# A change to a kernel

A Trainium2 kernel in raw Bass. Each change is traced through the code before it is run; then its result is given, and at the end why.

## The inputs

From the reference program:

~~~python
kernel_name = 'mk_conv_seq_d2_conv_nchw128_r4_8f1e76'
~~~

The reference program's inputs, by name, type and shape:

~~~text
x: float32 [8, 32, 32, 32]
L0_conv_ln1_g: float32 [32]
L0_conv_ln1_b: float32 [32]
L0_conv_scale: float32 [1]
L0_conv_q1: float32 [32, 32, 1, 1]
L0_conv_q3: float32 [32, 32, 3, 3]
L0_conv_k1: float32 [32, 32, 1, 1]
L0_conv_k3: float32 [32, 32, 3, 3]
L0_conv_v1: float32 [32, 32, 1, 1]
L0_conv_v3: float32 [32, 32, 3, 3]
L0_conv_o_w: float32 [32, 32, 1, 1]
L0_conv_ln2_g: float32 [32]
L0_conv_ln2_b: float32 [32]
L0_conv_g1: float32 [64, 32, 1, 1]
L0_conv_g3: float32 [64, 64, 3, 3]
L0_conv_i1: float32 [64, 32, 1, 1]
L0_conv_i3: float32 [64, 64, 3, 3]
L0_conv_r1: float32 [32, 64, 1, 1]
L1_conv_conv1_w: float32 [32, 32, 3, 3]
L1_conv_conv1_b: float32 [32]
L1_conv_conv2_w: float32 [32, 32, 3, 3]
L1_conv_conv2_b: float32 [32]
L1_conv_mask_w: float32 [32, 32, 3, 3]
L1_conv_mask_b: float32 [32]
L1_conv_q_w: float32 [32, 32, 1, 1]
L1_conv_q_b: float32 [32]
L1_conv_k_w: float32 [32, 32, 1, 1]
L1_conv_k_b: float32 [32]
L1_conv_v_w: float32 [32, 32, 1, 1]
L1_conv_v_b: float32 [32]
~~~

## The kernel

This version passes the check below. Parts that the changes do not touch are left out, as marked.

~~~python
from contextlib import ExitStack
import concourse.bass as bass
from concourse import mybir
F32 = mybir.dt.float32
BF16 = mybir.dt.bfloat16
ALU = mybir.AluOpType
ACT = mybir.ActivationFunctionType
AX = mybir.AxisListType
P = 128
B, C, H, W = 8, 32, 32, 32
PAIRS = B // 2
R = P // C
RH = H // R
BLK = RH * W
PW = W + 2
PLANE = (H + 2) * W
D = 4
EC = 64
# ... lines 19 to 21 left out
TH, TW = 4, 8
KH, KW = TH + 2, TW + 2
KEYS = KH * KW
TA, TB = RH // TH, W // TW
UNITS = 2 * TA * TB
UPB = UNITS // 2
KSLOT = 64
GI_BANKS = (1, 2, 0, 3)
K_EQ, K_HEAD, K_SELJ, K_AVG, K_ID, K_WIN = 0, 32, 160, 164, 292, 420
K_END = K_WIN + UPB * KEYS
V_BC1, V_BC2, V_BM, V_BQ, V_BK, V_BV, V_SCALE, V_LN, V_OW = 0, 1, 2, 3, 4, 5, 6, 7, 7 + 4 * W
V_END = V_OW + D * C
WD = W // D
SLOTS = D + 3
I_MEAN, I_SHIFT, I_MOMENT, I_WAIT, I_BLOCK_VAR, I_VAR, I_RSTD = range(7)
class Signal:
    def __init__(self, sem, per_pair, start):
        counts = [per_pair] * PAIRS if isinstance(per_pair, int) else per_pair
        self.sem, self.counts, self.start = sem, counts, start
# ... lines 41 to 43 left out
    def before(self, pair):
        return self.at(pair, 0)
    def done(self, pair):
        return self.at(pair, self.counts[pair])
def build(nc, x, shape_consts, vectors, w1_qkv, w3_qkv, w1_gi, w3_gi, conv_w, l1_qkv, r1_t, out):
    with ExitStack() as ctx:
        def sb(name, shape, dt=F32):
            return ctx.enter_context(nc.sbuf_tensor(name, shape, dt))
# ... lines 52 to 54 left out
        def signal(name, per_pair, start=0):
            signals.append(Signal(sem(name), per_pair, start))
            return signals[-1]
        ps = ctx.enter_context(nc.psum_tensor("ps", [P, 8, BANK], F32))
        kc = sb("kc", [P, K_END])
        vec = sb("vec", [P, V_END])
# ... lines 61 to 79 left out
        out_s = [sb(f"out_s_{n}", [P, 2, BLK]) for n in (1, 2)]
# ... lines 81 to 90 left out
        ln_s = [sb(f"ln_s_{n}", [P, 4, 2 * RH]) for n in (1, 2)]
        qk_t = sb("qk_t", [P, 2, BANK])
        v4 = sb("v4", [P, 2, BLK])
        sc_m = sb("sc_m", [P, 2 * D, C])
        sc_d = sb("sc_d", [P, 2 * D])
        sm = sb("sm", [P, 4, 2 * D])
        mix_p = sb("mix_p", [P, 2, D, C])
        mix_s = sb("mix_s", [P, 2, C])
        mix = sb("mix", [P, 2, R, C])
        gate = sb("gate", [P, 2, BANK])
        gi = sb("gi", [P, 2, BANK])
        hn = sb("hn", [P, 2, BLK])
        hc = sb("hc", [P, 2, BLK])
        st6 = sb("st6", [P, 2, 6])
        st = sb("st", [P, 2, 2])
        inorm_v = sb("inorm_v", [P, 7, 2])
        th = sb("th", [P, 2 * BLK])
        msk = [sb(f"msk_{n}", [P, 2 * BLK]) for n in (1, 2)]
        omm = [sb(f"omm_{n}", [P, 2 * BLK]) for n in (1, 2)]
        xm = sb("xm", [P, 2, RH + 2, PW])
# ... lines 111 to 117 stand in the diff
        out1 = sb("out1", [P, 2 * BLK])
        res = [sb(f"res_{n}", [P, 2 * BLK]) for n in (1, 2)]
        pv = sb("pv", [P, 2 * BLK])
        dif = sb("dif", [P, 2 * BLK])
        table_in = sb("table_in", [P, 1])
        busy = sb("busy", [P, BANK], BF16)
        s_consts, s_vec = sem("shape_consts_loaded"), sem("vectors_loaded")
        s_w_qkv, s_w_gi = sem("qkv_weights_loaded"), sem("gate_info_weights_loaded")
        s_diag, s_x0 = sem("other_weights_loaded"), sem("first_image_loaded")
        s_zero, s_zero_bd, s_late = sem("planes_cleared"), sem("weights_cleared"), sem("window_buffers_cleared")
        s_fold, s_wready = sem("folds_in_psum"), sem("constants_prepared")
        s_busy = sem("busy_operand_set")
        copies = [{"dve": [(3, r) for r in range(R)] + [(0, r) for r in range(R)],
                   "act": [(1, 3)] + [(2, r) for r in range(R)],
                   "dma": [(1, r) for r in range(3)]} for _ in range(PAIRS)]
        image_copies = {"dve": [(3, r) for r in range(R)] + [(0, r) for r in range(R)],
                        "act": [(1, r) for r in range(1, R)] + [(2, r) for r in range(R)],
                        "dma": [(1, 0)]}
        copies[1] = {"dve": [(3, r) for r in range(R)] + [(0, 0), (0, 1)],
                     "act": [(1, 2), (1, 3)] + [(2, r) for r in range(R)],
# ... lines 138 to 142 left out
        later = [0] + [1] * (PAIRS - 1)
# ... lines 144 to 146 left out
        first = [1] + [0] * (PAIRS - 1)
# ... lines 148 to 174 left out
        g_c1_sb = signal("conv1_in_sbuf", 1)
        g_in = signal("inorm_steps", 7)
        g_avg = signal("inorm_averages", 2, start=1)
        g_inr = signal("inorm_rstd", 1)
        g_act = signal("conv1_centered", 1, start=1)
        g_win = signal("weights_scaled", 2)
        g_sc = signal("act_scaled", 1)
        g_lr = signal("lrelu_done", 1, start=1)
        g_mk = signal("mask_in_psum", 1)
        g_c2 = signal("conv2_in_psum", 1, start=1)
        g_th = signal("tanh_done", 1)
        g_xm = signal("masked_steps", 2, start=1)
        g_halo = signal("halo_copied", 32)
        g_q = signal("q_in_psum", 1)
        g_k = signal("k_in_psum", 1)
        g_v = signal("v_in_psum", 1, start=1)
        g_q_sb = signal("q_in_sbuf", 1)
        g_k_sb = signal("k_in_sbuf", 2)
        g_v_sb = signal("v_in_sbuf", 2)
        g_s = signal("sims_in_psum", 2, start=1)
# ... lines 195 to 202 stand in the diff
        g_res = signal("residual_steps", 3, start=1)
        g_fin = signal("final_steps", 2, start=1)
        g_out = signal("out_stored", 16, start=1)
        block = ctx.enter_context(nc.Block())
        x_dram, out_dram = [t.rearrange("n p m -> p n m") for t in (x, out)]
        def is_first(pair):
            return pair == 0
        def conv1_bank(early):
            return 0 if early else 4
        def average_bank(early):
            return 2 if early else 5
        def mask_bank(early):
            return 3 if early else 6
        def conv2_bank(early):
            return 6 if early else 7
        def q_bank(early):
            return 0 if early else 4
        def sims_bank(early):
            return 2 if early else 5
        def values_banks(early):
            return (1, 0) if early else (7, 4)
        def flat(t):
            return t.rearrange("p i m -> p (i m)")
# ... lines 226 to 235 left out
        def slot_planes(pair, s, r, images=slice(0, 2)):
# ... lines 237 to 258 left out
        def _(sp):
            def load(dst, loaded, pair):
                sp.dma_start(flat(dst[:, :, :]).unsqueeze(1), x_dram[:, bass.ts(pair, 1), :])\
# ... lines 262 to 264 left out
            sp.dma_start(vec[:, :], vectors).then_inc(s_vec, 16)
# ... lines 266 to 292 left out
            def store(pair):
                sp.wait_ge(g_fin.sem, g_fin.done(pair))
                sp.dma_start(out_dram[:, bass.ts(pair, 1), :], flat(out_s[pair % 2][:, :, :]).unsqueeze(1))\
                  .then_inc(g_out.sem, 16)
# ... lines 297 to 309 left out
            def step(pair, norm):
                if norm:
                    load_norm(pair + 3)
                load_res(pair + 2)
                ln2_planes(pair + 1)
                halo(pair)
                if norm:
                    ln1_planes(pair + 3)
                else:
                    ln2_planes(pair + 2)
                store(pair)
            load_norm(1)
            sp.wait_ge(s_zero, Z_LN1)
            first_planes(0)
            first_planes(1)
            load_res(0)
            ln1_planes(1)
            load_norm(2)
            load_res(1)
            ln1_planes(2)
            step(0, True)
            step(PAIRS - 3, False)
            but_last, last = PAIRS - 2, PAIRS - 1
# ... lines 333 to 339 stand in the diff
            nc.gpsimd.memset(neg_half[:, :], -0.5).then_inc(s_zero, 1)
            nc.gpsimd.memset(ones[:, :], 1.0).then_inc(s_zero, 1)
            def clear(t, done=s_zero):
                nc.gpsimd.memset(t[:], 0.0).then_inc(done, 1)
            def first_rstd(i):
                g, rs, rows = g_im[i], g_im_rs[i], slice(RH * i, RH * i + RH)
                pool.wait_ge(g.sem, g.at(0, 5))
                nc.gpsimd.tensor_tensor(ln_s[0][:, 3, rows], ln_s[0][:, 2, rows], neg_half[:, rows], ALU.pow)\
                  .then_inc(rs.sem, 1)
            def rstd(n, pair):
                g, rs = g_ln[n], g_rs[n]
                pool.wait_ge(g.sem, g.at(pair, 5))
                nc.gpsimd.tensor_tensor(ln_s[n][:, 3, :], ln_s[n][:, 2, :], neg_half[:, :], ALU.pow)\
                  .then_inc(rs.sem, 1)
            def inorm_rstd(pair):
                pool.wait_ge(g_in.sem, g_in.at(pair, 7))
                nc.gpsimd.tensor_tensor(inorm_v[:, I_RSTD, :], inorm_v[:, I_VAR, :], neg_half[:, 0:2], ALU.pow)\
                  .then_inc(g_inr.sem, 1)
            def scaled_weights(pair):
                pool.wait_ge(g_inr.sem, g_inr.done(pair))
                pool.wait_ge(g_c2.sem, g_c2.before(pair))
# ... lines 361 to 365 left out
            def complement(pair):
                g = g_res
                pool.wait_ge(g_xm.sem, g_xm.at(pair, 1))
                if pair > 1:
                    pool.wait_ge(g_fin.sem, g_fin.done(pair - 2))
                nc.gpsimd.tensor_tensor(omm[pair % 2][:, :], ones[:, :], msk[pair % 2][:, :], ALU.subtract).then_inc(g.sem, 1)
            def residual(pair):
# ... lines 373 to 376 left out
                nc.gpsimd.tensor_tensor(dif[:, :], msk[pair % 2][:, :], out1[:, :], ALU.mult).then_inc(g.sem, 1)
                pool.wait_ge(g.sem, g.at(pair, 2))
                nc.gpsimd.tensor_tensor(res[pair % 2][:, :], dif[:, :], flat(x2[pair % 2][:, :, :]), ALU.add)\
                  .then_inc(g.sem, 1)
            def final(pair, behind):
                g = g_fin
                pool.wait_ge(g_pv_sb.sem, g_pv_sb.done(pair))
                pool.wait_ge(g_res.sem, g_res.done(behind))
                nc.gpsimd.tensor_tensor(dif[:, :], pv[:, :], omm[pair % 2][:, :], ALU.mult).then_inc(g.sem, 1)
                pool.wait_ge(g.sem, g.at(pair, 1))
                if pair > 1:
                    pool.wait_ge(g_out.sem, g_out.done(pair - 2))
                nc.gpsimd.tensor_tensor(flat(out_s[pair % 2][:, :, :]), dif[:, :], res[pair % 2][:, :], ALU.add)\
# ... lines 390 to 433 left out
            step(PAIRS - 3, False)
            but_last, last = PAIRS - 2, PAIRS - 1
# ... lines 436 to 444 left out
        def _(act):
# ... lines 446 to 461 left out
            def planes(name, src, dst, src_ready, reader, pair):
# ... lines 463 to 466 left out
                else:
                    act.wait_ge(reader.sem, reader.before(pair))
                    shift_copies(act_copy, src, dst, 1, (R - 1,))
                    shift_copies(act_copy, src, dst, 2, range(R)).then_inc(planes_by[name]["act"].sem, 1)
            def qk_t_evac(pair, i):
                act.wait_ge(g_qkt.sem, g_qkt.at(pair, i + 1))
                act.wait_ge(g_gram.sem, g_gram.before(pair))
                nc.scalar.activation(qk_t[:, i, :], ps[:, i, :], ACT.Copy).then_inc(g_qkt_sb.sem, 1)
            def v4_evac(pair):
                act.wait_ge(g_v4.sem, g_v4.done(pair))
                act.wait_ge(g_y.sem, g_y.before(pair))
                nc.scalar.activation(v4[:, :, :].rearrange("p i m -> p (i m)"), ps[:, 2, :], ACT.Copy)\
                  .then_inc(g_v4_sb.sem, 1)
            def load_exp_table():
                nc.scalar.activation(table_in[:, :], vec[:, V_SCALE:V_SCALE + 1], ACT.Exp)
# ... lines 482 to 484 left out
            def gelu(pair, i):
                act.wait_ge(g_i.sem, g_i.at(pair, 2 * i + 1))
                act.wait_ge(g_gi.sem, g_gi.before(pair))
# ... lines 488 to 495 left out
            def conv1_evac(pair, early=False):
                act.wait_ge(g_in.sem, g_in.at(pair, 1))
                act.wait_ge(g_act.sem, g_act.before(pair))
                nc.scalar.activation(hc[:, :, :].rearrange("p i m -> p (i m)"), ps[:, conv1_bank(early), :],
                                     ACT.Identity, bias=vec[:, V_BC1:V_BC1 + 1]).then_inc(g_c1_sb.sem, 1)
            def tanh_mask(pair, early=False):
                act.wait_ge(g_mk.sem, g_mk.done(pair))
                act.wait_ge(g_xm.sem, g_xm.before(pair))
                nc.scalar.activation(th[:, :], ps[:, mask_bank(early), :], ACT.Tanh, bias=half_bm[:, 0:1], scale=0.5)\
                  .then_inc(g_th.sem, 1)
            def out1_evac(pair, early=False):
                act.wait_ge(g_c2.sem, g_c2.done(pair))
                act.wait_ge(g_res.sem, g_res.before(pair))
                nc.scalar.activation(out1[:, :], ps[:, conv2_bank(early), :], ACT.Identity,
                                     bias=vec[:, V_BC2:V_BC2 + 1])\
                  .then_inc(g_o1.sem, 1)
            def q_evac(pair, early=False):
                act.wait_ge(g_q.sem, g_q.done(pair))
                act.wait_ge(g_s.sem, g_s.before(pair))
                nc.scalar.activation(q_rows[:, :, :].rearrange("p u m -> p (u m)"), ps[:, q_bank(early), :], ACT.Identity,
                                     bias=vec[:, V_BQ:V_BQ + 1]).then_inc(g_q_sb.sem, 1)
            def k_evac(pair, early=False):
                act.wait_ge(g_k.sem, g_k.done(pair))
                for i in range(2):
                    nc.scalar.activation(k_h[:, i, :, :].rearrange("p y x -> p (y x)"),
                                         ps[:, sims_bank(early) + i, 0:(RH + 2) * PW], ACT.Identity,
# ... lines 522 to 530 stand in the diff
                act.wait_ge(g_v.sem, g_v.before(pair))
                for ia in range(2 * TA):
                    i, a = ia // TA, ia % TA
                    for b in range(TB):
                        ins = nc.scalar.activation(
                            xw[:, TB * ia + b, :].rearrange("p (y x) -> p y x", x=KW),
                            xm[:, i, TH * a:TH * a + KH, TW * b:TW * b + KW], ACT.Copy)
                    ins.then_inc(g_xw.sem, 1)
            def window_exp(pair):
                for h in range(2):
                    act.wait_ge(g_sm.sem, g_sm.at(pair, 2 * h + 2))
                    pr = prob[:, UPB * h:UPB * h + UPB, 0:KEYS]
                    nc.scalar.activation(pr, pr, ACT.Exp).then_inc(g_we.sem, 1)
            def probs_t(pair, early=False):
# ... lines 545 to 551 stand in the diff
                                             ACT.Copy).then_inc(g_t_sb.sem, 1)
            def pv_evac(pair):
                act.wait_ge(g_pv.sem, g_pv.done(pair))
                act.wait_ge(g_fin.sem, g_fin.before(pair))
                nc.scalar.activation(pv[:, :], ps[:, 5, :], ACT.Identity, bias=vec[:, V_BV:V_BV + 1])\
                  .then_inc(g_pv_sb.sem, 1)
            def ln1_planes(pair):
                planes("ln1", ln1_out, sh_ln1, g_ln[0], g_v4, pair)
            def ln2_planes(pair):
                ln2_copies(pair, ([(1, R - 1)] if is_first(pair) else []) + [(2, r) for r in range(R)], done=True)
            def x2_planes(pair):
                planes("x2", x2[pair % 2], sh_x2, g_x2, g_c1, pair)
            def in_planes(pair):
                planes("in", act_c, sh_in, g_lr, g_c2, pair)
            def step(pair, norm):
                load_exp_table()
                if is_first(pair):
                    ln2_copies(1, [(2, r) for r in range(3)])
                else:
                    squares(1, pair + 1)
# ... lines 572 to 584 left out
                out1_evac(pair)
# ... lines 586 to 632 left out
            step(0, True)
            step(PAIRS - 3, False)
            but_last, last = PAIRS - 2, PAIRS - 1
            gelu(last, 0)
            conv1_evac(but_last)
            in_planes(but_last)
            gelu(last, 1)
            load_exp_table()
            x2_planes(last)
            tanh_mask(but_last)
            out1_evac(but_last)
            conv1_evac(last, True)
            q_evac(but_last)
            k_evac(but_last)
            in_planes(last)
            key_windows(but_last)
            window_exp(but_last)
            tanh_mask(last, True)
            v_evac(but_last)
            q_evac(last, True)
# ... lines 653 to 663 stand in the diff
                nc.vector.memset(t[:], 0.0).then_inc(s_zero_bd, 1)
            nc.vector.memset(ln1_out[:, :, :, :], 0.0).then_inc(s_zero_bd, 1)
            nc.vector.memset(busy[:, :], 1.0).then_inc(s_busy, 1)
            def folded_qkv():
                dve.wait_ge(s_fold, 1)
                qk_f = ps[:, 0, 0:12 * C].rearrange("p (d m y o) -> p d m y o", d=2, m=2, o=C)
                for d in range(2):
                    nc.vector.tensor_copy(w_qk[:, :, d, :, :].rearrange("p y m o -> p m y o"), qk_f[:, d])\
                      .then_inc(s_wready, 1)
                nc.vector.tensor_copy(w_v[:, :, :], ps[:, 2, 0:3 * C].rearrange("p (y o) -> p y o", o=C))\
                  .then_inc(s_wready, 1)
            def other_constants():
                dve.wait_ge(s_fold, 2)
                gi_f = ps[0:3 * C, 6, 0:6 * EC].rearrange("p (m y o) -> p m y o", m=2, o=EC)
                nc.vector.tensor_copy(w_gi[:, :, :, :].rearrange("p y m o -> p m y o"), gi_f).then_inc(s_wready, 1)
                nc.vector.reciprocal(inv_scale[:, :], vec[:, V_SCALE:V_SCALE + 1]).then_inc(s_wready, 1)
                nc.vector.tensor_scalar(half_bm[:, :], vec[:, V_BM:V_BM + 1], 0.5, None, ALU.mult)\
                  .then_inc(s_wready, 1)
                dve.wait_ge(s_consts, 16)
                nc.vector.tensor_copy(ident_bf[:, :], kc[:, K_ID:K_ID + P]).then_inc(s_wready, 1)
# ... lines 684 to 688 left out
            def ln_per_row(n, k):
                return ln_s[n][:, k, :].unsqueeze(2).broadcast_to([P, 2 * RH, W])
            def ln_per_col(k):
                return vec[:, V_LN + W * k:V_LN + W * k + W].unsqueeze(1).broadcast_to([P, 2 * RH, W])
            def first_per_row(k, i):
                return ln_s[0][:, k, RH * i:RH * i + RH].unsqueeze(2).broadcast_to([P, RH, W])
            def first_per_col(k):
                return vec[:, V_LN + W * k:V_LN + W * k + W].unsqueeze(1).broadcast_to([P, RH, W])
# ... lines 697 to 704 left out
            def first_var(i):
# ... lines 706 to 709 left out
                nc.vector.tensor_scalar(ln_s[0][:, 2, rows], ln_s[0][:, 1, rows], 1.0 / W, EPS, ALU.mult, ALU.add)\
# ... lines 711 to 744 left out
            def ln_var(n, pair):
# ... lines 746 to 749 left out
                nc.vector.tensor_scalar(ln_s[n][:, 2, :], ln_s[n][:, 1, :], 1.0 / W, EPS, ALU.mult, ALU.add)\
# ... lines 751 to 777 left out
            def planes_read(name, pair):
                for engine, g in planes_by[name].items():
                    if engine != "dve":
                        dve.wait_ge(g.sem, g.before(pair))
            def planes(name, src, dst, src_ready, reader, pair):
# ... lines 783 to 786 left out
                else:
                    dve.wait_ge(reader.sem, reader.before(pair))
# ... lines 789 to 798 left out
            def per_image(col):
                return sm[:, 3, col:col + 2].unsqueeze(2).broadcast_to([P, 2, D])
            def head_scores(pair):
                g = g_score
                dve.wait_ge(g_gram.sem, g_gram.done(pair))
                eq = kc[:, K_EQ:K_EQ + C].unsqueeze(1).broadcast_to([P, 2 * D, C])
# ... lines 805 to 817 left out
            def head_mix(pair):
# ... lines 819 to 826 left out
                for i in range(2):
                    p_b = sm[:, 0, D * i:D * i + D].unsqueeze(2).broadcast_to([P, D, C])
                    ow = vec[:, V_OW:V_OW + D * C].rearrange("p (e o) -> p e o", o=C)
# ... lines 830 to 835 left out
                sel = kc[:, K_SELJ:K_SELJ + R].unsqueeze(2).broadcast_to([P, R, C])
                for i in range(2):
                    mul = nc.vector.tensor_tensor(mix[:, i, :, :], sel,
                                                  mix_s[:, i, :].unsqueeze(1).broadcast_to([P, R, C]), ALU.mult)
                mul.then_inc(g.sem, 1)
            def ln2_center(pair):
                dve.wait_ge(g_y.sem, g_y.done(pair))
                dve.wait_ge(g_x.sem, g_x.done(pair))
                nc.vector.tensor_tensor(flat(x1[pair % 2][:, :, :]), ps[:, 3, :], flat(x_res[:, :, :]), ALU.add)\
# ... lines 845 to 858 left out
            def gated(pair, i):
                dve.wait_ge(g_gelu.sem, g_gelu.at(pair, i + 1))
                dve.wait_ge(g_i.sem, g_i.at(pair, 2 * i + 2))
                dve.wait_ge(g_r1.sem, g_r1.before(pair))
                nc.vector.tensor_tensor(gi[:, i, :], ps[:, GI_BANKS[2 * i + 1], :],
                                        gate[:, i, :], ALU.mult).then_inc(g_gi.sem, 1)
            def x2_sum(pair):
# ... lines 866 to 869 left out
                nc.vector.tensor_tensor(flat(x2[pair % 2][:, :, :]), ps[:, 1, :], flat(x1[pair % 2][:, :, :]), ALU.add)\
                  .then_inc(g_x2.sem, 1)
            def inorm(pair, early=False):
                g = g_in
                dve.wait_ge(g_c1.sem, g_c1.done(pair))
                dve.wait_ge(g_avg.sem, g_avg.before(pair))
# ... lines 876 to 884 left out
                nc.vector.tensor_scalar(inorm_v[:, I_BLOCK_VAR, :], st[:, :, 1], EPS, None, ALU.add)\
                  .then_inc(g.sem, 1)
            def inorm_mean(pair, early=False):
# ... lines 888 to 892 left out
                nc.vector.tensor_scalar(inorm_v[:, I_MEAN, :], ps[:, average_bank(early), 0:2],
                                        vec[:, V_BC1:V_BC1 + 1], None, ALU.add)\
                  .then_inc(g.sem, 1)
                dve.wait_ge(g.sem, g.at(pair, 4))
                for i in range(2):
                    shift = inorm_v[:, I_SHIFT, i:i + 1]
                    ins = nc.vector.scalar_tensor_tensor(
                        out=inorm_v[:, I_MOMENT, i:i + 1], in0=shift, scalar=shift,
                        in1=inorm_v[:, I_BLOCK_VAR, i:i + 1], op0=ALU.mult, op1=ALU.add)
                ins.then_inc(g.sem, 1)
            def center(pair):
                dve.wait_ge(g_c1_sb.sem, g_c1_sb.done(pair))
                dve.wait_ge(g_in.sem, g_in.at(pair, 5))
                dve.wait_ge(g_lr.sem, g_lr.before(pair))
# ... lines 907 to 913 left out
            def lrelu(pair):
                dve.wait_ge(g_c2.sem, g_c2.before(pair))
                dve.wait_ge(g_act.sem, g_act.done(pair))
                planes_read("in", pair)
                nc.vector.scalar_tensor_tensor(out=flat(act_c[:, :, :]), in0=flat(hn[:, :, :]), scalar=SLOPE,
                                               in1=flat(hn[:, :, :]), op0=ALU.mult, op1=ALU.max)\
# ... lines 920 to 922 left out
            def scaled_act(pair):
                dve.wait_ge(g_inr.sem, g_inr.done(pair))
                dve.wait_ge(g_lr.sem, g_lr.done(pair))
                dve.wait_ge(g_xm.sem, g_xm.before(pair))
# ... lines 927 to 930 left out
            def masked(pair):
# ... lines 932 to 934 left out
                nc.vector.tensor_scalar(msk[pair % 2][:, :], th[:, :], 0.5, 0.5, ALU.mult, ALU.add)\
# ... lines 936 to 945 left out
            def window_softmax(pair, early=False):
                g = g_sm
                dve.wait_ge(g_t.sem, g_t.before(pair))
                for h in range(2):
                    units = slice(UPB * h, UPB * h + UPB)
                    sims = ps[:, sims_bank(early) + h, 0:UPB * KEYS].rearrange("p (u k) -> p u k", k=KEYS)
                    dve.wait_ge(g_s.sem, g_s.at(pair, h + 1))
                    nc.vector.reduce_max(wsm[:, 0, units], sims, AX.X).then_inc(g.sem, 1)
                    dve.wait_ge(g.sem, g.at(pair, 2 * h + 1))
                    nc.vector.tensor_tensor(prob[:, units, 0:KEYS], sims, wsm[:, 0, units].unsqueeze(2)
                                            .broadcast_to([P, UPB, KEYS]), ALU.subtract).then_inc(g.sem, 1)
            def window_probs(pair):
                g = g_sm
                for h in range(2):
                    units = slice(UPB * h, UPB * h + UPB)
                    dve.wait_ge(g_we.sem, g_we.at(pair, h + 1))
                    nc.vector.reduce_sum(wsm[:, 1, units], prob[:, units, 0:KEYS], AX.X).then_inc(g.sem, 1)
                    dve.wait_ge(g.sem, g.at(pair, 3 * h + 5))
                    nc.vector.reciprocal(wsm[:, 2, units], wsm[:, 1, units]).then_inc(g.sem, 1)
                    dve.wait_ge(g.sem, g.at(pair, 3 * h + 6))
# ... lines 966 to 988 stand in the diff
                planes("x2", x2[pair % 2], sh_x2, g_x2, g_c1, pair)
            def step(pair, norm):
                if not is_first(pair):
                    ln2_center(pair + 1)
                    ln_var(1, pair + 1)
                inorm(pair)
                inorm_mean(pair)
                center(pair)
                variance(pair)
                lrelu(pair)
                in_planes(pair)
                head_scores(pair + 2)
                if is_first(pair):
                    ln2_copies(1, [(0, 3)], done=True)
                else:
                    ln2_apply(pair + 1)
                scaled_act(pair)
                head_max(pair + 2)
                masked(pair)
                head_mix(pair + 2)
# ... lines 1009 to 1069 left out
            step(PAIRS - 3, False)
            but_last, last = PAIRS - 2, PAIRS - 1
            inorm(but_last)
            inorm_mean(but_last)
            center(but_last)
            variance(but_last)
            lrelu(but_last)
            in_planes(but_last)
            gated(last, 0)
            scaled_act(but_last)
            gated(last, 1)
            x2_all(last)
            masked(but_last)
            inorm(last, True)
            inorm_mean(last, True)
            center(last)
            variance(last, True)
            lrelu(last)
            in_planes(last)
            scaled_act(last)
# ... lines 1090 to 1098 stand in the diff
            pe.wait_ge(s_w_qkv, 32)
            pe.wait_ge(s_zero_bd, 4)
            for d in range(2):
                for m in range(2):
                    for s in range(3):
                        at, q = 3 * C * (2 * d + m), C * (s + d)
                        nc.tensor.matmul(ps[q:q + C, 0, at:at + 3 * C], w1a[:, C * m:C * m + C],
                                         w3a[:, s, m, :], start=True, stop=True)
            for s in range(3):
                mm = nc.tensor.matmul(ps[C * s:C * s + C, 2, 0:3 * C], w1a[:, 2 * C:3 * C], w3a[:, s, 2, :],
                                      start=True, stop=True)
            mm.then_inc(s_fold, 1)
            pe.wait_ge(s_w_gi, 32)
            for m in range(2):
                for s in range(3):
                    mm = nc.tensor.matmul(ps[C * s:C * s + C, 6, 3 * EC * m:3 * EC * m + 3 * EC],
                                          w1b[:, C * m:C * m + C], w3b[:, s, m, :], start=True, stop=True)
            mm.then_inc(s_fold, 1)
            def stay_busy(n, bank, at=0):
                for _ in range(n):
                    nc.tensor.matmul(ps[:, bank, at:BANK], busy[:, 0:P], busy[:, 0:BANK - at],
                                     start=True, stop=True)
            def block_conv(planes, bank, weight):
                for dy in range(3):
                    for r in range(R):
                        mm = nc.tensor.matmul(ps[C * r:C * r + C, bank, :], weight(dy),
                                              plane(planes)[:, :, RH * r + dy:RH * r + dy + RH, 0:W],
                                              start=(dy == 0), stop=(dy == 2))
                return mm
# ... lines 1128 to 1133 left out
            def qk(pair, i, halves=(0, 1)):
# ... lines 1135 to 1138 left out
                if i == 1 and not is_first(pair):
                    pe.wait_ge(g_x2.sem, g_x2.before(pair - 1))
                for h in halves:
                    for d in range(0, D, 2):
                        to = ps[:, i, 2 * P * h:2 * P * h + 2 * P]\
                            .rearrange("p (m d c) -> p d m c", m=2, d=D)[:, d:d + 2, :, :]
                        for dy in range(3):
                            y = H // 2 * h + dy
                            mm = nc.tensor.matmul(to, sh_ln1[pair % 2][:, d, i, WD * y:WD * y + P],
                                                  w_qk[:, dy, :, :, :].rearrange("p d m c -> p (d m c)"),
                                                  start=(dy == 0), stop=(dy == 2), skip_group_check=True)
                if 1 in halves:
                    mm.then_inc(g_qkt.sem, 1)
            def v_by_head(pair, rows=range(3)):
                for dy in rows:
                    for d in range(D):
                        mm = nc.tensor.matmul(ps[C * d:C * d + C, 2, :], w_v[:, dy, :],
                                              sh_ln1[pair % 2][:, d, :, WD * dy:WD * dy + WD * H],
                                              start=(dy == 0), stop=(dy == 2))
                if 2 in rows:
                    mm.then_inc(g_v4.sem, 1)
            def gram(pair):
                if not is_first(pair):
                    pe.wait_ge(g_x1.sem, g_x1.done(pair - 1))
                for i in range(2):
                    pe.wait_ge(g_qkt_sb.sem, g_qkt_sb.at(pair, i + 1))
                    t = qk_t[:, i, :].rearrange("p (h m k) -> p h m k", h=2, m=2)
                    for h in range(2):
                        mm = nc.tensor.matmul(ps[:, 3, P * i:P * i + P], t[:, h, 1, :], t[:, h, 0, :],
                                              start=(h == 0), stop=(h == 1))
                mm.then_inc(g_gram.sem, 1)
# ... lines 1170 to 1173 left out
            def attn_out(pair):
                pe.wait_ge(g_score.sem, g_score.done(pair))
                pe.wait_ge(g_v4_sb.sem, g_v4_sb.done(pair))
                for i in range(2):
                    mm = nc.tensor.matmul(ps[:, 3, BLK * i:BLK * i + BLK],
                                          mix[:, i, :, :].rearrange("p j o -> p (j o)"), v4[:, i, :],
                                          start=True, stop=True)
                mm.then_inc(g_y.sem, 1)
# ... lines 1182 to 1185 left out
            def gate_info(pair, n, rows=range(3)):
                xs = plane(sh_ln2[pair % 2])
                for dy in rows:
                    for h in range(2):
                        y = H // 2 * h + dy
                        mm = nc.tensor.matmul(ps[EC * h:EC * h + EC, GI_BANKS[n], :], w_gi[:, dy, n % 2, :],
                                              xs[:, n // 2, y:y + H // 2, 0:W], start=(dy == 0), stop=(dy == 2))
                if 2 in rows:
                    mm.then_inc(g_i.sem, 1)
            def reduce_1(pair):
                pe.wait_ge(g_gi.sem, g_gi.done(pair))
                for r in range(R):
                    mm = nc.tensor.matmul(ps[C * r:C * r + C, 1, :], w_r1[:, r // 2, :],
                                          gi[:, :, BLK * (r % 2):BLK * (r % 2) + BLK], start=True, stop=True)
                mm.then_inc(g_r1.sem, 1)
            def conv1(pair, early=False):
                if not early:
                    pe.wait_ge(g_t_sb.sem, g_t_sb.before(pair))
                planes_ready("x2", pair)
                block_conv(sh_x2, conv1_bank(early), lambda dy: w_conv[:, 0, dy, :]).then_inc(g_c1.sem, 1)
            def average_mean(pair, early=False):
                avg = kc[:, K_AVG:K_AVG + P]
                pe.wait_ge(g_in.sem, g_in.at(pair, 2))
                if not early:
                    pe.wait_ge(g_pv_sb.sem, g_pv_sb.before(pair))
# ... lines 1211 to 1216 left out
            def refine_conv(k, bank, images):
                for i in images:
                    for dy in range(3):
                        for r in range(R):
                            mm = nc.tensor.matmul(ps[C * r:C * r + C, bank, BLK * i:BLK * i + BLK],
# ... lines 1222 to 1224 left out
                return mm
            def mask_conv(pair, early=False, images=(0, 1)):
                planes_ready("in", pair)
                pe.wait_ge(g_win.sem, g_win.done(pair))
                mm = refine_conv(1, mask_bank(early), images)
                if 1 in images:
                    mm.then_inc(g_mk.sem, 1)
            def conv2(pair, early=False, images=(0, 1)):
                mm = refine_conv(0, conv2_bank(early), images)
                if 1 in images:
                    mm.then_inc(g_c2.sem, 1)
            def window_q(pair, early=False):
                pe.wait_ge(g_xm.sem, g_xm.done(pair))
                for ia in range(2 * TA):
                    i, a = ia // TA, ia % TA
                    rhs = xm[:, i, 1 + TH * a:1 + TH * a + TH, 1:1 + W]\
                        .rearrange("p y (b x) -> p b y x", x=TW)
                    mm = nc.tensor.matmul(ps[:, q_bank(early), P * ia:P * ia + P], w_bd[:, 0, :], rhs, start=True, stop=True)
                mm.then_inc(g_q.sem, 1)
            def window_k(pair, early=False, busy_for=0):
                if not early:
                    pe.wait_ge(g_pv_sb.sem, g_pv_sb.before(pair))
                    stay_busy(busy_for, 5)
# ... lines 1248 to 1250 left out
                for i in range(2):
                    mm = nc.tensor.matmul(ps[:, sims_bank(early) + i, 0:(RH + 2) * PW], w_bd[:, 1, :],
                                          xm[:, i, :, :].rearrange("p y x -> p (y x)"), start=True, stop=True)
                mm.then_inc(g_k.sem, 1)
            def window_v(pair, early=False):
                if not early:
                    pe.wait_ge(g_o1.sem, g_o1.done(pair))
                pe.wait_ge(g_q_sb.sem, g_q_sb.done(pair))
                pe.wait_ge(g_xw.sem, g_xw.done(pair))
                for u in range(UNITS):
                    half, t = u % 2, u // 2
                    mm = nc.tensor.matmul(ps[KSLOT * half:KSLOT * half + KEYS, values_banks(early)[t // 4],
                                             P * (t % 4):P * (t % 4) + P],
                                          xw[:, u, :], w_bd[:, 2, :], start=True, stop=True)
                mm.then_inc(g_v.sem, 1)
            def window_scores(pair, early=False):
                pe.wait_ge(g_q_sb.sem, g_q_sb.done(pair))
                pe.wait_ge(g_k_sb.sem, g_k_sb.done(pair))
                for bank in range(2):
                    nc.tensor.matmul(ps[:, sims_bank(early) + bank, 0:UPB * KEYS], ident_bf[:, :], win_bf[:, :],
                                     start=True, stop=False, skip_group_check=True)
                    for n in range(UPB):
                        u = UPB * bank + n
                        i, a, b = u // (TA * TB), u // TB % TA, u % TB
                        for r in range(R):
                            rows = slice(C * r, C * r + C)
                            mm = nc.tensor.matmul(ps[rows, sims_bank(early) + bank, KEYS * n:KEYS * n + KEYS],
                                                  q_rows[rows, u, :],
# ... lines 1279 to 1286 stand in the diff
                    mm = nc.tensor.transpose(ps[:, values_banks(early)[t // 4], P * (t % 4):P * (t % 4) + P],
                                             prob[:, 2 * t:2 * t + 2, :].rearrange("p u k -> p (u k)"),
                                             kc[:, K_ID:K_ID + P])
                    if t % 4 == 3:
# ... lines 1291 to 1304 stand in the diff
            def step(pair, norm):
                if not is_first(pair):
                    attn_out(pair + 1)
                qk(pair + 2, 0)
                conv1(pair)
                average_mean(pair)
                qk(pair + 2, 1, (0,))
                average_var(pair)
                qk(pair + 2, 1, (1,))
                gram(pair + 2)
                v_by_head(pair + 2)
                mask_conv(pair)
                by_head(pair + 2)
                conv2(pair)
                front_read(pair + 2)
                if norm:
                    planes_ready("ln2", pair + 1)
                    gate_info(pair + 1, 0, (0,))
                else:
                    stay_busy(4, 5)
# ... lines 1325 to 1336 left out
                window_v(pair)
# ... lines 1338 to 1341 left out
                probs_transposed(pair)
                if norm:
                    stay_busy(4, 6)
# ... lines 1345 to 1348 left out
            stay_busy(12, 5)
            pe.wait_ge(g_im[0].sem, g_im[0].done(0))
            stay_busy(5, 5)
# ... lines 1352 to 1359 left out
            stay_busy(8, 5)
            attn_out(0)
            stay_busy(5, 5)
# ... lines 1363 to 1367 left out
            stay_busy(2, 5)
# ... lines 1369 to 1379 left out
            stay_busy(7, 5)
# ... lines 1381 to 1383 left out
            step(PAIRS - 3, False)
            but_last, last = PAIRS - 2, PAIRS - 1
# ... lines 1386 to 1388 left out
            window_out(PAIRS - 3)
# ... lines 1390 to 1393 left out
            average_var(but_last)
            gate_info(last, 1, (2,))
            gate_info(last, 2)
            gate_info(last, 3)
            mask_conv(but_last, images=(0,))
            reduce_1(last)
            mask_conv(but_last, images=(1,))
            conv2(but_last)
            conv1(last, True)
            window_q(but_last)
            average_mean(last, True)
            window_k(but_last)
            average_var(last, True)
            window_scores(but_last)
            stay_busy(3, 1)
            mask_conv(last, True)
            window_v(but_last)
            window_q(last, True)
            pe.wait_ge(g_sm.sem, g_sm.at(but_last, 4))
            conv2(last, True, images=(0,))
# ... lines 1414 to 1425 stand in the diff
    p = np.arange(P)
    c = np.zeros((P, K_END), np.float32)
    c[:, K_EQ:K_EQ + C] = p[:, None] % C == np.arange(C)
    c[:, K_HEAD:K_HEAD + P] = (p[:, None] // C == p // C) & (p[:, None] % C // D == p % C // D)
    c[:, K_SELJ:K_SELJ + R] = p[:, None] % D == np.arange(R)
    c[:, K_AVG:K_AVG + P] = (p[:, None] % C == p % C) / R
    c[:, K_ID:K_ID + P] = np.eye(P)
    y, x = p[:, None] % (TH * TW) // TW, p[:, None] % TW
    ky, kx = np.arange(KEYS) // KW, np.arange(KEYS) % KW
    near = (ky >= y) & (ky <= y + 2) & (kx >= x) & (kx <= x + 2)
    c[:, K_WIN:K_END] = np.tile(np.where(near, 0.0, -1e30), (1, UPB))
    return c
def kernel(**inputs):
    import numpy as np
    import concourse.bacc as bacc
    from concourse.bass_utils import run_bass_kernel_spmd
    a = {k: np.asarray(v) for k, v in inputs.items()}
    L0 = {k[8:]: v for k, v in a.items() if k.startswith("L0_conv_")}
    L1 = {k[8:]: v for k, v in a.items() if k.startswith("L1_conv_")}
    def by_partition(v):
# ... lines 1446 to 1452 left out
    arrays = {
        "x": a["x"].reshape(PAIRS, 2, C, R, BLK).transpose(0, 3, 2, 1, 4).reshape(PAIRS, P, 2 * BLK),
# ... lines 1455 to 1475 left out
    args.append(nc.dram_tensor("out_x", (PAIRS, P, 2 * BLK), F32, kind="ExternalOutput").ap())
    build(nc, *args)
    out = run_bass_kernel_spmd(nc, [feed], core_ids=[0]).results[0]["out_x"]
    return out.reshape(PAIRS, R, C, 2, BLK).transpose(0, 3, 2, 1, 4).reshape(B, C, H, W)
~~~

## The check

Each version is built for the chip and then run in the instruction-level simulator with its race detector on. The run must end, and the outputs must be finite and agree with the reference within bounds. A version can fail by a data race, a semaphore race, a deadlock, NaN or inf, wrong values, a read of memory that it has not written, or a refusal by the build. The simulator fills memory that was never written with NaN and refuses most reads of bytes that still belong to an earlier tile.

## Change 1, to the kernel above

~~~diff
--- before.py
+++ after.py
@@ -111,7 +111,7 @@
         q_rows = sb("q_rows", [P, UNITS, TH * TW])
         k_h = sb("k_h", [P, 2, RH + 2, PW])
         xw = sb("xw", [P, UNITS, KEYS])
-        v_t = sb("v_t", [P, UNITS // 2, P])
+        v_t = [sb(f"v_t_{n}", [P, UNITS // 2, P]) for n in (1, 2)]
         prob = sb("prob", [P, UNITS, KSLOT])
         wsm = sb("wsm", [P, 3, UNITS])
         p_t = sb("p_t", [P, UNITS // 2 * R, 2, TH * TW])
@@ -195,8 +195,9 @@
         g_sm = signal("window_softmax_steps", 10)
         g_we = signal("window_exp", 2)
         g_t = signal("probs_t_in_psum", 2, start=1)
-        g_t_sb = signal("probs_t_in_sbuf", [4] * (PAIRS - 1) + [2], start=1)
-        g_t_dve = signal("last_probs_t_in_sbuf", [0] * (PAIRS - 1) + [2])
+        g_t_sb = signal("probs_t_in_sbuf", [4] * (PAIRS - 2) + [2, 2], start=1)
+        g_t_dve = signal("last_probs_t_in_sbuf", [0] * (PAIRS - 2) + [2, 2])
+        g_last = signal("last_final_steps", [0] * (PAIRS - 1) + [2])
         g_pv_sb = signal("window_out_in_sbuf", 1, start=1)
         g_pv = signal("window_out_in_psum", 1, start=1)
         g_o1 = signal("out1_in_sbuf", 1)
@@ -333,7 +334,6 @@
             halo(but_last)
             halo(last)
             store(but_last)
-            store(last)
             sp.wait_ge(g_out.sem, g_out.done(last))
         @block.gpsimd
         def _(pool):
@@ -522,9 +522,10 @@
                                          bias=vec[:, V_BK:V_BK + 1]).then_inc(g_k_sb.sem, 1)
             def v_evac(pair, early=False):
                 act.wait_ge(g_v.sem, g_v.done(pair))
-                act.wait_ge(g_pv.sem, g_pv.before(pair))
+                if pair > 1:
+                    act.wait_ge(g_pv.sem, g_pv.done(pair - 2))
                 for h in range(2):
-                    nc.scalar.activation(v_t[:, 4 * h:4 * h + 4, :].rearrange("p u m -> p (u m)"),
+                    nc.scalar.activation(v_t[pair % 2][:, 4 * h:4 * h + 4, :].rearrange("p u m -> p (u m)"),
                                          ps[:, values_banks(early)[h], :], ACT.Copy).then_inc(g_v_sb.sem, 1)
             def key_windows(pair):
                 act.wait_ge(g_halo.sem, g_halo.done(pair))
@@ -545,7 +546,7 @@
                 act.wait_ge(g_pv.sem, g_pv.before(pair))
                 for t in range(2):
                     act.wait_ge(g_t.sem, g_t.at(pair, t + 1))
-                    for h in range(1 if early else 2):
+                    for h in range(1 if pair > 1 else 2):
                         rows = slice(KSLOT * h, KSLOT * h + KSLOT)
                         nc.scalar.activation(p_t[rows, 4 * R * t:4 * R * t + 4 * R, h, :],
                                              ps[rows, values_banks(early)[t], :].rearrange("p (q m) -> p q m", m=TH * TW),
@@ -653,11 +654,14 @@
             k_evac(last, True)
             key_windows(last)
             probs_t(but_last)
-            out1_evac(last, True)
             window_exp(last)
             v_evac(last, True)
+            out1_evac(last, True)
             pv_evac(but_last)
             probs_t(last, True)
+            act.wait_ge(g_last.sem, g_last.done(last))
+            act.dma_start(out_dram[:, bass.ts(last, 1), :], flat(out_s[last % 2][:, :, :]).unsqueeze(1))\
+               .then_inc(g_out.sem, 16)
         @block.vector
         def _(dve):
             for t in (w_bd, w_r1, ps[:, 0, 0:12 * C], ps[:, 2, 0:3 * C]):
@@ -966,23 +970,22 @@
                     nc.vector.tensor_tensor(prob[:, units, 0:KEYS], prob[:, units, 0:KEYS], wsm[:, 2, units]
                                             .unsqueeze(2).broadcast_to([P, UPB, KEYS]), ALU.mult)\
                       .then_inc(g.sem, 1)
-            def last_probs_t(pair):
+            def last_probs_t(pair, early):
                 dve.wait_ge(g_pv.sem, g_pv.before(pair))
                 for t in range(2):
                     dve.wait_ge(g_t.sem, g_t.at(pair, t + 1))
                     nc.vector.tensor_copy(p_t[KSLOT:P, 4 * R * t:4 * R * t + 4 * R, 1, :],
-                                          ps[KSLOT:P, values_banks(True)[t], :].rearrange("p (q m) -> p q m", m=TH * TW))\
+                                          ps[KSLOT:P, values_banks(early)[t], :].rearrange("p (q m) -> p q m", m=TH * TW))\
                       .then_inc(g_t_dve.sem, 1)
             def final(pair):
-                g = g_fin
-                dve.wait_ge(g_fin.sem, g_fin.before(pair))
+                g = g_last
                 dve.wait_ge(g_res.sem, g_res.done(pair))
                 dve.wait_ge(g_pv.sem, g_pv.done(pair))
-                nc.vector.scalar_tensor_tensor(out=dif[:, :], in0=ps[:, sims_bank(True), :], scalar=vec[:, V_BV:V_BV + 1],
+                nc.vector.scalar_tensor_tensor(out=th[:, :], in0=ps[:, sims_bank(True), :], scalar=vec[:, V_BV:V_BV + 1],
                                                in1=omm[pair % 2][:, :], op0=ALU.add, op1=ALU.mult).then_inc(g.sem, 1)
                 dve.wait_ge(g.sem, g.at(pair, 1))
                 dve.wait_ge(g_out.sem, g_out.done(pair - 2))
-                nc.vector.tensor_tensor(flat(out_s[pair % 2][:, :, :]), dif[:, :], res[pair % 2][:, :], ALU.add)\
+                nc.vector.tensor_tensor(flat(out_s[pair % 2][:, :, :]), th[:, :], res[pair % 2][:, :], ALU.add)\
                   .then_inc(g.sem, 1)
             def x2_all(pair):
                 x2_sum(pair)
@@ -1090,9 +1093,10 @@
             window_softmax(but_last)
             masked(last)
             window_probs(but_last)
+            last_probs_t(but_last, False)
             window_softmax(last, True)
             window_probs(last)
-            last_probs_t(last)
+            last_probs_t(last, True)
             final(last)
         @block.tensor
         def _(pe):
@@ -1279,8 +1283,8 @@
                                                   k_h[rows, i, TH * a:TH * a + KH, TW * b:TW * b + KW],
                                                   start=False, stop=(n == UPB - 1), skip_group_check=True)
                     mm.then_inc(g_s.sem, 1)
-            def probs_transposed(pair, early=False):
-                for t in range(UNITS // 2):
+            def probs_transposed(pair, early=False, pieces=range(UNITS // 2)):
+                for t in pieces:
                     if t % 4 == 0:
                         pe.wait_ge(g_v_sb.sem, g_v_sb.at(pair, t // 4 + 1))
                         pe.wait_ge(g_sm.sem, g_sm.at(pair, 3 * (t // 4) + 7))
@@ -1291,14 +1295,14 @@
                         mm.then_inc(g_t.sem, 1)
             def window_out(pair, early=False):
                 pe.wait_ge(g_t_sb.sem, g_t_sb.done(pair))
-                if early:
+                if pair > 1:
                     pe.wait_ge(g_t_dve.sem, g_t_dve.done(pair))
                 for t in range(UNITS // 2):
                     i, a, b = t // (TA * TB // 2), t // (TB // 2) % TA, 2 * (t % (TB // 2))
                     for r in range(R):
                         o = ps[C * r:C * r + C, sims_bank(early), :]\
                             .rearrange("p (i a y b x) -> p i a b y x", i=2, a=TA, b=TB, x=TW)
-                        mm = nc.tensor.matmul(o[:, i, a, b:b + 2, :, :], v_t[:, t, C * r:C * r + C],
+                        mm = nc.tensor.matmul(o[:, i, a, b:b + 2, :, :], v_t[pair % 2][:, t, C * r:C * r + C],
                                               p_t[:, R * t + r, :, :].rearrange("p h m -> p (h m)"),
                                               start=True, stop=True)
                 mm.then_inc(g_pv.sem, 1)
@@ -1414,12 +1418,12 @@
             window_k(last, True)
             probs_transposed(but_last)
             window_scores(last, True)
+            window_v(last, True)
             conv2(last, True, images=(1,))
-            window_v(last, True)
+            probs_transposed(last, True, range(4))
             window_out(but_last)
-            stay_busy(6, 7)
-            probs_transposed(last, True)
-            stay_busy(7, 7)
+            probs_transposed(last, True, range(4, 8))
+            stay_busy(3, 7)
             window_out(last, True)
 def shape_constants():
     import numpy as np
~~~

### Trace

1. The diff, hunk by hunk.
   - `v_t` becomes two `[128, 8, 128]` fp32 buffers, 4096 B per partition each.
   - `g_t_sb` counts become [4,4,2,2] and `g_t_dve` counts [0,0,2,2]; new `g_last` has [0,0,0,2].
   - SP loses `store(last)`.
   - `v_evac` waits `g_pv.done(pair - 2)` when `pair > 1` and writes `v_t[pair % 2]`.
   - `probs_t` does only the lower rows when `pair > 1`.
   - In the ACT tail, `out1_evac(last)` moves behind `v_evac(last)`, and ACT issues the last store.
   - `last_probs_t` takes `early`. `final` uses `th` and `g_last`, and loses the wait on `g_fin.before`.
   - The DVE tail gains `last_probs_t(but_last, False)`.
   - `probs_transposed` takes `pieces`; `window_out` uses `pair > 1` and `v_t[pair % 2]`.
   - In the PE tail, `window_v(last)` goes before the second half of `conv2`, the last transposes are split around `window_out(but_last)`, and fillers shrink.

2. Constants: PAIRS = 4, so but_last = 2 and last = 3. RH = 8, TA = 2, TB = 4, UNITS = 16, UPB = 8, KEYS = 60. The body of `at` is left out; its use fits start plus earlier counts plus the step.

3. Do the `probs_t` counts agree? Pairs 0 and 1 do 2 × 2 = 4 ACT increments. Pairs 2 and 3 do 2 × 1 = 2, plus two from DVE. `g_t_sb.done` is then 5, 9, 11, 13; `g_t_dve.done` is 2 for pair 2 and 4 for pair 3. `window_out` waits on both for pairs 2 and 3, so no half of `p_t` is unguarded.

4. Is `p_t` overwritten early by DVE? `dve.wait_ge(g_pv.sem, g_pv.before(pair))` holds pair 2 behind `window_out(1)` and pair 3 behind `window_out(2)`. ACT has the same wait. The two write disjoint partitions, 0–63 and 64–127.

5. Do ACT and DVE collide in PSUM? Both read bank 7 or 4 for pair 2, and bank 1 or 0 for pair 3, on rows 0–63 and 64–127. The Trainium skill's PSUM page says different 32-partition quadrants of one bank may be accessed together. PE meanwhile may be writing the other bank of the pair only. The later `stay_busy(3, 7)` writes bank 7, but it follows `window_out(but_last)`, whose two waits cover both engines' reads.

6. `v_t` across pairs. Pair 0 writes `v_t[0]`, pair 1 `v_t[1]`; neither has an earlier reader. Pair 2 rewrites `v_t[0]` after `g_pv.done(0)`, pair 3 `v_t[1]` after `g_pv.done(1)`. Before `window_out(pair)`, PE passed `g_v_sb.at(pair, 1)` and `at(pair, 2)` in that pair's transposes. Reads and writes both select `pair % 2`.

7. Rows 60–63 and 124–127 of the values banks are evacuated though `window_v` writes only 60 rows per half. Could they be unwritten? For the last pair, bank 1 received full 128-row writes from `stay_busy(3, 1)` and `reduce_1`, and bank 0 from `window_q(last, True)`. These stay finite and lie ahead of the moved `window_v(last)`. The clearing of prob's padding is in left-out lines the diff does not alter.

8. Is the moved `window_v(last, True)` safe in banks 1 and 0? It waits `g_q_sb.done(3)`, so bank 0's q is out, and `g_xw.done(3)`. Bank 1's `reduce_1` result was read by `x2_sum(last)`, on which the planes awaited by `conv1(last, True)` depend; that call is earlier on PE. Nothing engine-side reads bank 1 until `v_evac`.

9. Split transposes. Pieces 0–3 enter at t = 0, wait `g_v_sb.at(3, 1)` and `g_sm.at(3, 7)`, write bank 1 and increment `g_t` at t = 3. Pieces 4–7 enter at t = 4, wait `at(3, 2)` and `at(3, 10)`, write bank 0 and increment at t = 7. Bank 1 is thus overwritten only after its values left; ACT may still be reading bank 0 then, a different bank.

10. Is there a cycle in the tail?
    - PE reaches `probs_transposed(2)` after `window_k(3)`; its inputs come from `window_probs(2)` and `v_evac(2)`, both before the new DVE and ACT waits.
    - DVE `last_probs_t(2)` then passes; `window_softmax(3)` needs `window_scores(3)`, which needs only q and k evacuations issued earlier on ACT.
    - ACT runs `probs_t(2)`, `window_exp(3)` (from DVE softmax), and `v_evac(3)` (from `window_v(3)`, on PE before the second half of `conv2`). Then `out1_evac(3)` takes `g_c2.done(3)`.
    - PE's pieces 0–3 need `v_evac(3)` and `window_probs(3)`, both free by then. Next comes `window_out(2)`, which releases `pv_evac(2)`, `probs_t(3)` and `last_probs_t(3)`.
    - `window_out(3)` follows, then DVE `final`, then the ACT store.

    Left-out waits in `window_k` could matter, but that call keeps its place relative to its producers. Every edge points backwards.

11. Does the later `out1_evac(3)` starve Pool in a circle? `residual(3)` waits for out1; ACT's following `pv_evac(2)` waits `g_fin.before(2)`, that is final of pair 1, which needs no pair-3 out1 if its `behind` is 2. That call is left out. Even with `behind` 3, `out1_evac(3)` precedes `pv_evac(2)` on ACT. No loop opens. Bank 6 for `conv2(last)` is protected by the unchanged wait on `g_sm.at(but_last, 4)`.

12. `final` without the `g_fin` wait: Pool may still be using `dif` for pair 2. The DVE code now writes `th`, also `[128, 512]` fp32. Its last reader is `masked(3)`; `g_res.done(3)` includes `complement(3)`, which waited `g_xm.at(3, 1)`, so that read has completed. No later `tanh_mask` writes `th`. `omm[1]` and `res[1]` are covered by `g_res.done(3)`, and bank 2 by `g_pv.done(3)`. The second instruction waits `g_last.at(3, 1)` = 1. Only one input is PSUM, which is legal.

13. `out_s[1]`: `g_out.done(1)` = 33 guards store(1)'s read. Could store(2) increments fill that count? The Trainium skill's DMA page warns that two DMAs sharing one semaphore can do so. Store(2) could be in flight at this wait before the change too, from the same SP queue, and dropping the `g_fin` wait only lets the wait come earlier. The new ACT store is issued after this wait, so it adds no candidate there.

14. Final store: ACT waits `g_last.done(3)` = 2 and issues a HWDGE copy, legal from ACT. Stores 2 and 3 may overlap on two queues, but SP's only later wait is `g_out.done(last)` = 65, which needs all four sixteens. The pair-3 `g_fin` increments vanish; the printed waits on it stop at `done(2)`.

15. Weighing: no fault follows from the printed lines. The riskiest new access is DVE writing `th` and `out_s[1]` without ordering against Pool's pair-2 final. It is closed by the separate scratch buffer, `dve.wait_ge(g_res.sem, g_res.done(pair))` and the `g_out` wait. A residual doubt is the detector's view of `g_out` being raised from two queues. The forecast is a pass.

Verdict before the run: it passes the check (chance of passing: 85 in 100).

### Result

The version passed the check.

## Why change 1 passed

A near version deadlocked:

~~~text
DeadlockException: Deadlock detected!
simulate(): machine quiescent with 7 timeline(s) still parked — deadlock:
  Core 0: PE waits for ACT, ACT waits for PE.
  Core 0: PE is stuck at I-2671 (EventSemaphore, just before kernel.py:1290): v_in_sbuf (Sem177) is 6 and must be >= 7. ACT I-689 (Activation, kernel.py:527) would add 1, but ACT is stuck at it; 1 more instruction would add to it.
  Core 0: ACT is stuck at I-689 (Activation, kernel.py:527): window_out_in_psum (Sem186) is 3 and must be >= 4. PE I-2709 (Matmult, kernel.py:1304) would add 1, but comes 37 instructions after I-2671, where PE is stuck; 1 more instruction would add to it.
[cut]
~~~

From that version to this one:

~~~diff
--- before.py
+++ after.py
@@ -112,5 +112,5 @@
         k_h = sb("k_h", [P, 2, RH + 2, PW])
         xw = sb("xw", [P, UNITS, KEYS])
-        v_t = sb("v_t", [P, UNITS // 2, P])
+        v_t = [sb(f"v_t_{n}", [P, UNITS // 2, P]) for n in (1, 2)]
         prob = sb("prob", [P, UNITS, KSLOT])
         wsm = sb("wsm", [P, 3, UNITS])
@@ -523,7 +523,8 @@
             def v_evac(pair, early=False):
                 act.wait_ge(g_v.sem, g_v.done(pair))
-                act.wait_ge(g_pv.sem, g_pv.before(pair))
+                if pair > 1:
+                    act.wait_ge(g_pv.sem, g_pv.done(pair - 2))
                 for h in range(2):
-                    nc.scalar.activation(v_t[:, 4 * h:4 * h + 4, :].rearrange("p u m -> p (u m)"),
+                    nc.scalar.activation(v_t[pair % 2][:, 4 * h:4 * h + 4, :].rearrange("p u m -> p (u m)"),
                                          ps[:, values_banks(early)[h], :], ACT.Copy).then_inc(g_v_sb.sem, 1)
             def key_windows(pair):
@@ -1302,5 +1303,5 @@
                         o = ps[C * r:C * r + C, sims_bank(early), :]\
                             .rearrange("p (i a y b x) -> p i a b y x", i=2, a=TA, b=TB, x=TW)
-                        mm = nc.tensor.matmul(o[:, i, a, b:b + 2, :, :], v_t[:, t, C * r:C * r + C],
+                        mm = nc.tensor.matmul(o[:, i, a, b:b + 2, :, :], v_t[pair % 2][:, t, C * r:C * r + C],
                                               p_t[:, R * t + r, :, :].rearrange("p h m -> p (h m)"),
                                               start=True, stop=True)
~~~

The change puts `probs_transposed(last, True, range(4))` ahead of `window_out(but_last)` on PE. Those transposes wait at `g_v_sb.at(pair, t // 4 + 1)`, which is 7 for pair 3, so `v_evac(last, True)` must run before `window_out(2)`.

The line that allows this is `act.wait_ge(g_pv.sem, g_pv.done(pair - 2))`. For pair 3 it asks for 1 + 2 = 3, which `window_out(1)` has already supplied. It is safe because `v_t[pair % 2]` sends pair 3 to `v_t[1]`, while `window_out(2)` still reads `v_t[0]`.

The near version has one `v_t` and waits `g_pv.before(pair)`, 1 + 3 = 4. Its message shows the circle: PE at I-2671 has `v_in_sbuf` 6 and needs 7; ACT at I-689 has `window_out_in_psum` 3 and needs 4, which I-2709, behind I-2671 on PE, would give. Before the change all of `probs_transposed(last, True)` followed `window_out(but_last)`, so the same wait closed no circle. Dropping the wait on a single `v_t` would let ACT overwrite values `window_out(2)` has yet to read (not run). The rule comes from the code and the message.

The trace in hindsight. The forecast was right. Steps 6, 9 and 10 decided it: the two buffers, the early transposes and the tail order. Step 10 never joins `g_pv.done(1)` = 3 to the cycle test, and step 15 names `th` and `out_s[1]` as riskiest instead.

Step 5 is false: "PE meanwhile may be writing the other bank of the pair only". While pair 2's banks 7 and 4 are evacuated, PE may also write banks 2, 3, 1, 0 and 6; during pair 3's evacuation, which waits for `window_out(2)` to end, `stay_busy(3, 7)` writes bank 7. None is a bank then read there.

Steps 2, 7, 10, 11 and 12 lean partly on left-out lines. The pass settles the detector doubt of step 15; step 13's shared DMA count on the chip stays open (not run).

To carry over. When a consumer of the next pair is moved ahead of the current pair's last reader on an in-order queue, follow its producer's buffer-reuse wait: if that wait needs the reader now behind it, the queues deadlock unless a second buffer lets the wait point one pair further back.
